# A change to a kernel

A Trainium2 kernel in raw Bass. Each change is traced through the code before it is run; then its result is given, and at the end why.

## The inputs

The reference program's inputs, by name, type and shape:

~~~text
L0_attn_x: float32 [1, 4096, 256]
L0_attn_w_in_local: float32 [768, 256]
L0_attn_b_in_local: float32 [768]
L0_attn_w_out_local: float32 [256, 256]
L0_attn_b_out_local: float32 [256]
L0_attn_w_in_global: float32 [768, 256]
L0_attn_b_in_global: float32 [768]
L0_attn_w_out_global: float32 [256, 256]
L0_attn_b_out_global: float32 [256]
L0_ffn_gate_weight: float32 [32, 256]
L0_ffn_e_score_correction_bias: float32 [32]
L0_ffn_experts_gate_up: float32 [32, 256, 256]
L0_ffn_experts_down: float32 [32, 256, 128]
L0_ffn_shared_gate_w: float32 [256, 256]
L0_ffn_shared_up_w: float32 [256, 256]
L0_ffn_shared_down_w: float32 [256, 256]
~~~

## The kernel

This version passes the check below. Parts that the changes do not touch are left out, as marked.

~~~python
from contextlib import ExitStack
import numpy as np
import concourse.bass as bass
from concourse import mybir
F32 = mybir.dt.float32
I32 = mybir.dt.int32
U32 = mybir.dt.uint32
ALU = mybir.AluOpType
ACT = mybir.ActivationFunctionType
X_AXIS = mybir.AxisListType.X
P = 128
D = 256
KC = D // P
T = 4096
NT = T // P
E = 32
I = 128
SI = 256
TOPK = 6
# ... lines 20 to 29 left out
ROW = D + 2 * E
COL_W, COL_DEST = D, D + E
CAP = P + T
NOWHERE = 2 * T * TOPK
# ... lines 34 to 36 left out
def positive(eng, sem, value):
    if isinstance(value, int) and value <= 0:
        return
    eng.wait_ge(sem, value)
def by_pairs(eng, n, body):
    body(0, 0)
    body(1, 1)
    with eng.Fori(1, n // 2) as pair:
        body(pair * 2, 0)
        body(pair * 2 + 1, 1)
def visits(i, r, n, per):
    return per * (i // n) if isinstance(i, int) else i * (per // n) - (per // n) * r
# ... lines 49 to 52 left out
def pairs_by_two(eng, body, last):
    body(0, 0)
    body(1, 1)
    with eng.Fori(1, NT // 4 - 1) as g:
# ... lines 57 to 60 left out
class Steps:
    def __init__(self, eng, sem):
        self.eng, self.sem, self.base, self.n = eng, sem, 0, 0
# ... lines 64 to 68 left out
    def sync(self):
        self.eng.wait_ge(self.sem, self.base + self.n)
# ... lines 71 to 73 left out
def build(nc, x_in, gate_t, gate_bias, wgu_in, wdn_in, wsg_in, wsu_in, wsd_in,
          wi_l, bi_l, wo_l, bo_l, wi_g, bi_g, wo_g, bo_g, out):
    ctx = ExitStack()
    with ctx:
# ... lines 78 to 81 left out
        rows_dram = nc.dram_tensor("dispatch_rows", [E * CAP, ROW], F32).ap()
        answers_dram = nc.dram_tensor("answers", [T * TOPK, D], F32).ap()
# ... lines 84 to 99 left out
        before = sb("before", [P, P])
# ... lines 101 to 121 left out
        msk = sb("msk", [P, 2, E + 8 - TOPK])
# ... lines 123 to 125 left out
        mrep = sb("mrep", [P, 2, E + 8 - TOPK])
# ... lines 127 to 133 left out
        idx = sb("idx", [P, 4, 8], I32)
# ... lines 135 to 139 left out
        rows = blk
# ... lines 141 to 149 left out
        ans = sb("ans", [P, 2, TOPK * D])
        PARTS = ((0, 4), (4, TOPK))
# ... lines 152 to 173 left out
        qkt = share(4, P)
        ssub = share(HL, SEG)
        pt = share(HL, SEG)
        osb = share(D)
        ot = share(D)
        means = flat[:, TOPK * D * 2 - 2 * 4 * D:]
        vv = sb("vv", [P, 2, D])
        smax = sb("smax", [P, HL])
        nmax = sb("nmax", [P, HL])
        psum_ = sb("psum_", [P, HL])
        prob = sb("prob", [P, HL, SEG])
        rden = sb("rden", [P, HL])
        selt = sb("selt", [NSEG, P])
        glob = sb("glob", [NSEG, D])
        bvb = hsh[:].rearrange("p j s -> p (j s)")[:, 0:2 * KC * NSEG].rearrange("p (k s) -> p k s", k=2 * KC)
        ps = ctx.enter_context(nc.psum_tensor("ps", [P, 8, 512], F32))
        ld_x = [sem(f"ld_x{k}") for k in range(3)]
        ld_gate = sem("ld_gate")
        ld_shared = sem("ld_shared")
        ld_small = sem("ld_small")
        ld_exp = sem("ld_exp")
        padded = sem("padded")
        consts = sem("consts")
        vstep = sem("vector_step")
        vpassed = sem("vector_passed")
        ppassed = sem("pool_passed")
        pstep = sem("pool_step")
        block = ctx.enter_context(nc.Block())
        class RouteSems:
            def __init__(self, n):
                s = lambda name: sem(f"{name}_{n}")
                self.xn = s("rt_xn")
                self.xt = s("rt_xt")
                self.xts = s("rt_xts")
                self.store = [s("rt_store0"), s("rt_store1")]
                self.lg = s("rt_lg")
                self.ex = s("rt_ex")
                self.sel = s("rt_sel")
                self.rk = s("rt_rk")
                self.rkr = s("rt_rkr")
# ... lines 214 to 220 stand in the diff
                    self.sh_h = s("sh_h")
                    self.sh_d = s("sh_d")
                    self.sh_x = s("sh_x")
        class ExpertSems:
            def __init__(self, n):
                self.n = n
                s = lambda name: sem(f"{name}_{n}")
                self.cnt = s("tb_diag")
                self.bc = s("tb_bc")
                self.tab = s("tb_tab")
                self.ld = [s(f"ex_ld{q}") for q in range(4)]
                self.tx = s("ex_tx")
                self.xt = s("ex_xt")
                self.pick = s("ex_pick")
                self.gu = s("ex_gu")
                self.sg = s("ex_sg")
                self.h = s("ex_h")
                self.ht = s("ex_ht")
                self.hts = s("ex_hts")
                self.d = s("ex_d")
                self.y = s("ex_y")
                self.take = s("ex_take")
                self.scat = [s(f"ex_scat{q}") for q in range(4)]
        class CombineSems:
            def __init__(self, n):
                s = lambda name: sem(f"{name}_{n}")
                self.ans = [[s(f"cb_ans{part}_{j}") for j in range(2)] for part in range(2)]
                self.xs = [s(f"cb_xs{q}") for q in range(4)]
                self.gu = s("cb_gu")
                self.sg = s("cb_sg")
                self.h = s("cb_h")
                self.d = s("cb_d")
                self.red = s("cb_red")
                self.part = s("cb_part")
                self.sum = s("cb_sum")
                self.out = s("cb_out")
        class SumSems:
            def __init__(self):
                s = lambda name: sem(f"{name}_0")
                self.ans = [[s(f"cs_ans{part}_{j}") for j in range(2)] for part in range(2)]
# ... lines 261 to 264 left out
        R = [RouteSems(n) for n in range(2)]
# ... lines 266 to 305 left out
                                 ).then_inc(ld_gate, 16)
                if k == 1:
                    sp.dma_start(wsgu[:, :, 0:SI], wsg_in.rearrange("(c p) s -> p c s", p=P)).then_inc(ld_shared, 16)
                    sp.dma_start(wsgu[:, :, SI:2 * SI], wsu_in.rearrange("(c p) s -> p c s", p=P)
                                 ).then_inc(ld_shared, 16)
                    sp.dma_start(wsd[:], wsd_in.rearrange("(c p) d -> p c d", p=P)).then_inc(ld_shared, 16)
        def load_dense(sp):
            for dst, src in ((wil, wi_l), (wol, wo_l), (wig, wi_g), (wog, wo_g)):
                sp.dma_start(dst[:], src.rearrange("(c p) d -> p c d", p=P)).then_inc(ld_small, 16)
            with nc.allow_non_contiguous_dma(reason="biases to partitions, once"):
                sp.dma_start(bil[:], bi_l.rearrange("(c p) -> p c", p=P)).then_inc(ld_small, 16)
                sp.dma_start(big[:], bi_g.rearrange("(c p) -> p c", p=P)).then_inc(ld_small, 16)
            for k, b in enumerate((bo_l, bo_g)):
                sp.dma_start(bout[:, k, :], b.rearrange("(a d) -> a d", a=1).to_broadcast([P, D])
                             ).then_inc(ld_small, 16)
        def load_experts(sp, p):
            assert E == NT
            if isinstance(p, int):
                sp.wait_ge(consts, N_CONST)
            for k in range(2):
                sp.dma_start(rows_dram[bass.ds(p * (2 * CAP) + k * CAP, P), :], padt[:]).then_inc(padded, 16)
            sp.dma_start(wdn[:, bass.ds(p * (2 * D), 2 * D)], wdn_in[:, bass.ds(p * (2 * D), 2 * D)]
                         ).then_inc(ld_exp, 16)
            for c in range(KC):
                part = bass.ds(p * (4 * I), 4 * I)
                sp.dma_start(wgu[:, c, part], wgu_in[c][:, part]).then_inc(ld_exp, 16)
        def sp_route(sp, s, more=None):
            def store(i, j):
                sp.wait_ge(s.xts, i + 1)
                sp.dma_start(xnt_dram[bass.ds(i, 1)].rearrange("a p d -> (a p) d"),
                             xnt[:, j, :]).then_inc(s.store[j], 16)
            def pair(p):
                if more:
                    more(p)
                else:
                    for j in range(2):
                        store(p * 2 + j, j)
            pair(0)
            with sp.Fori(1, NT // 2) as p:
                pair(p)
# ... lines 346 to 352 stand in the diff
                for q in range(4):
                    n = g * 4 + q
                    first = sp.value_load(itab[0:1, bass.ds(n + 2 * P, 1)], min_val=0, max_val=E * CAP - P)
                    if not peeled:
                        sp.wait_ge(s.tx, n - 3)
                        sp.wait_ge(s.pick, n * 2 - 6)
                    sp.dma_start(blk[:, q, :], rows_dram[bass.ds(first, P), :]).then_inc(s.ld[q], 16)
            body(0, True)
            with sp.Fori(1, NB // 4) as g:
                body(g, False)
        def sp_sum(sp, x, s):
            ans_v = answers_dram.rearrange("(n p k) d -> n p (k d)", p=P, k=TOPK)
            def load_answers(i, j):
                positive(sp, s.four, i - 1)
                sp.dma_start(ans[:, j, 0:4 * D], ans_v[bass.ds(i, 1)][:, :, 0:4 * D].rearrange("a p d -> (a p) d")
                             ).then_inc(s.ans[0][j], 16)
                positive(sp, s.five, i - 1)
                positive(sp, s.own, i - 1)
                sp.dma_start(ans[:, j, 4 * D:], ans_v[bass.ds(i, 1)][:, :, 4 * D:].rearrange("a p d -> (a p) d")
                             ).then_inc(s.ans[1][j], 16)
            for q in range(4):
                sp.wait_ge(x.scat[q], 16 * (NB // 4))
            for i in range(2):
                load_answers(i, i)
            with sp.Fori(1, NT // 2) as pair:
                for j in range(2):
                    load_answers(pair * 2 + j, j)
        def sp_combine(sp, x, s, r):
            for j in range(2):
                sp.wait_ge(r.store[j], 16 * (NT // 2))
            ans_v = answers_dram.rearrange("(n p k) d -> n p (k d)", p=P, k=TOPK)
            def load_tokens(i, q):
                sp.dma_start(xs[:, q, 0:D], xnt_dram[bass.ds(i, 1)].rearrange("a p d -> (a p) d")
                             ).then_inc(s.xs[q], 16)
            def load_answers(i, j):
                for k, (a, b) in enumerate(PARTS):
                    positive(sp, s.red, i * 2 - 3 + k)
                    part = slice(a * D, b * D)
                    sp.dma_start(ans[:, j, part], ans_v[bass.ds(i, 1)][:, :, part].rearrange("a p d -> (a p) d")
                                 ).then_inc(s.ans[k][j], 16)
            sp.wait_ge(x.tx, NB)
            sp.wait_ge(x.pick, 2 * NB)
            for q in range(4):
                load_tokens(q, q)
            for q in range(4):
                sp.wait_ge(x.scat[q], 16 * (NB // 4))
            for q in range(2):
                load_answers(q, q % 2)
            with sp.Fori(0, NT // 4 - 1) as g:
                for q in range(4):
                    i = g * 4 + (q + 4)
                    sp.wait_ge(s.gu, i - 3)
                    load_tokens(i, q)
                    load_answers(i - 2, q % 2)
            for q in range(2, 4):
                load_answers(NT - 4 + q, q % 2)
        def make_consts(pool):
            st = Steps(pool, pstep)
            st.did(pool.memset(ones[:], 1.0))
            st.did(pool.memset(sel[:, 2, :], 0.0))
            st.did(pool.memset(gmax[:, :, NG:], FILLER))
            st.did(pool.memset(msk[:, :, E:], FILLER))
            st.did(pool.memset(padt[:, 0:COL_DEST], 0.0))
            st.did(pool.memset(padt[:, COL_DEST:ROW], float(NOWHERE)))
            st.did(pool.memset(seg_mean[:], 0.0))
            st.sync()
            pool.affine_select(out=ident[:], in_=ones[:], compare_op=ALU.is_equal, fill=0.0, base=0,
                               pattern=[[-1, P]], channel_multiplier=1).then_inc(consts, 1)
            pool.affine_select(out=before[:], in_=ones[:], compare_op=ALU.is_gt, fill=0.0, base=0,
                               pattern=[[1, P]], channel_multiplier=-1).then_inc(consts, 1)
            for q in range(4):
                for g in range(2):
                    st.then(pool.memset(seg_mean[g * SEG:(g + 1) * SEG, q, 2 * q + g:2 * q + g + 1], 1.0 / SEG))
            pool.sem_inc(consts, 1)
            def iota(dst, pattern, first, mul):
                pool.iota(dst, pattern=pattern, base=first, channel_multiplier=mul,
                          allow_small_or_imprecise_dtypes=True).then_inc(consts, 1)
            iota(iota_e[:], [[1, E]], 0, 0)
            iota(iota_cap[:], [[CAP, E]], P, 0)
            iota(iota_thr[:], [[P, E]], 0, 0)
            iota(iota_blk[:], [[P, 2]], 0, 1)
# ... lines 434 to 451 stand in the diff
            def step_of(i, k):
                return ((a_s, i + 1), (a_o, i), (a_qk, i + 2), (a_out, i), (a_v, i + 2), (a_pt, i + 1))[k]
            def pair(p, q0):
                pool.wait_ge(s.slots, p + 1)
                pool.wait_ge(s.rx, p + 1)
                pool.sem_inc(s.take, 1)
                for t in range(2):
                    i = p * 2 + (6 + t)
                    for k in range(TOPK):
                        if exists(i):
                            event, value = step_of(i, k)
                            if not isinstance(value, int) or value <= NT:
                                pool.wait_ge(event, value)
                                pool.sem_inc(s.take, 1)
                        q = q0 + t
                        pool.indirect_dma_start(
                            out=rows_dram, out_offset=bass.IndirectOffsetOnAxis(ap=idx[:, q, k:k + 1], axis=0),
                            in_=rows[:, q, :], in_offset=None).then_inc(s.scat[q], 16)
            with pool.Fori(0, 6) as g:
                pair(g * 2, 0)
                pair(g * 2 + 1, 2)
            for p in range(12, NT // 2):
                pair(p, 2 * (p % 2))
        def pool_experts(pool, s):
            with pool.Fori(0, NB // 4) as g:
                for q in range(4):
                    pool.wait_ge(s.y, g * 4 + (q + 1))
                    pool.sem_inc(s.take, 1)
                    pool.indirect_dma_start(
                        out=answers_dram, out_offset=bass.IndirectOffsetOnAxis(ap=didx[:, q:q + 1], axis=0),
                        in_=yb[:, q, :], in_offset=None, bounds_check=T * TOPK - 1,
                        oob_is_err=False).then_inc(s.scat[q], 16)
        def pool_combine(pool, s):
            def body(i, j):
                for k, sums in enumerate((two_sums[j][:, 0, :], two_sums[j][:, 1, :], third_sum[j])):
                    pool.wait_ge(s.red, i * 2 + (1 if k < 2 else 2))
                    if k:
                        pool.wait_ge(s.part, i * 3 + k)
                    pool.sem_inc(ppassed, 1)
                    pool.tensor_tensor(xtile(i), xtile(i), sums, ALU.add).then_inc(s.part, 1)
# ... lines 492 to 547 left out
            def body(p, k):
                transposed(p + 1, 1 - k)
                positive(pe, s.rkr, p)
                pe_route_rk(pe, s, p, VO)
                for t in range(2):
                    pe_shared_dn(pe, s, p * 2 + t, t)
                gate_up(p + 1)
# ... lines 555 to 566 left out
        def pe_experts(pe, s):
            now = [pe.alloc_register(f"expert_now{j}_{s.n}") for j in range(2)]
            old = [pe.alloc_register(f"expert_old{j}_{s.n}") for j in range(2)]
# ... lines 570 to 580 left out
            def step(n, q, m=None):
                j = q % 2
                if m is None or n < NB:
                    e = pe.snap(now[j], min_val=0, max_val=E - 1)
                    pe.wait_ge(s.xt, n + 1)
                    for c in range(KC):
                        g = mm(ps[:, GU + j, 0:2 * I], xbt[:, j, c * P:(c + 1) * P],
                               wgu[:, c, bass.ds(e * (2 * I), 2 * I)], start=(c == 0), stop=(c == KC - 1))
                    g.then_inc(s.gu, 1)
                if m is None or n + 1 < NB:
                    pe.reg_mov(old[1 - j], now[1 - j])
                    pe.reg_load(now[1 - j], itab[0:1, bass.ds(n + 1, 1)])
                elif n + 1 == NB:
                    pe.reg_mov(old[1 - j], now[1 - j])
                if m is None or n >= 2:
# ... lines 596 to 598 left out
                    mm(ps[:, DN + j, 0:D], hbt[:, j, :], wdn[:, bass.ds(e2 * D, D)]).then_inc(s.d, 1)
# ... lines 600 to 607 left out
        def pe_experts_run(pe, s):
# ... lines 609 to 611 left out
            with pe.Fori(1, NB // 4 - 1) as g:
# ... lines 613 to 616 left out
        def pe_combine(pe, s):
# ... lines 618 to 636 left out
            with pe.Fori(1, NT // 4) as g:
# ... lines 638 to 641 left out
        def pe_sum(pe, s):
            def body(i, q):
                j = q % 2
                pe.wait_ge(s.ans[0][j], 16 + visits(i, j, 2, 16))
                positive(pe, s.sum, i - 3)
                for k in range(4):
                    m = mm(ps[:, 2 + q, 0:D], ident[:], ans[:, j, k * D:(k + 1) * D], start=(k == 0), stop=False)
                m.then_inc(s.four, 1)
                pe.wait_ge(s.ans[1][j], 16 + visits(i, j, 2, 16))
                mm(ps[:, 2 + q, 0:D], ident[:], ans[:, j, 4 * D:5 * D], start=False).then_inc(s.five, 1)
            for i in range(4):
                body(i, i)
            with pe.Fori(1, NT // 4) as g:
                for q in range(4):
                    body(g * 4 + q, q)
        def pe_means(pe):
            out_ = ps[:].rearrange("p b n -> p (b n)")
            with pe.Fori(0, NT // 4) as g:
                for q in range(4):
                    pe.wait_ge(m_xn, g * 4 + (q + 1))
                    pe.sem_inc(m_passed, 1)
                    mm(out_[0:8, bass.ds(g * D, D)], seg_mean[:, q, :], rows[:, q, 0:D],
# ... lines 664 to 742 left out
        def pe_mix(pe, i, j):
            pe.wait_ge(a_pts, i + 1)
            pe.wait_ge(a_vs, i + 1)
            pe.sem_inc(a_passed, 1)
# ... lines 747 to 753 left out
        def pe_attend(pe, i, j, between):
# ... lines 755 to 784 left out
            pe.sem_inc(a_passed, 1)
# ... lines 786 to 793 left out
            def body(p, k):
                def first():
                    if pair_exists(p - 2):
                        pe.wait_ge(s.ex, p - 1)
                    pe_route_t(pe, s, p * 2 - 2, 2 * (1 - k))
                def ranks():
                    if pair_exists(p - 2):
                        pe.wait_ge(a_ex, min(p * 2 + 2, NT) if isinstance(p, int) else p * 2 + 2)
                        pe_route_rk(pe, s, p - 2, RK_ATTEND)
                def second():
                    pe_route_lg(pe, s, p * 2 - 2, 2 * (1 - k))
                    pe_route_t(pe, s, p * 2 - 1, 2 * (1 - k) + 1)
                def before_prob():
                    ranks()
                    if pair_exists(p - 1):
                        second()
                odd = {}
                odd["before prob"] = before_prob
                if pair_exists(p - 1):
                    odd["after v"] = first
                    odd["last"] = lambda: pe_route_lg(pe, s, p * 2 - 1, 2 * (1 - k) + 1)
                if pair_exists(p - 3):
                    pe.wait_ge(s.rkr, p - 2)
                if pair_exists(p):
                    pe_attend(pe, p * 2, 0, {})
                    pe_attend(pe, p * 2 + 1, 1, odd)
                else:
                    if p == NT // 2:
                        pe_mix(pe, NT - 1, 1)
                        pe_out(pe, NT - 1)
                    ranks()
                    if pair_exists(p - 1):
                        first()
                        second()
                        odd["last"]()
            pe_t2(pe, 0)
            pe_qk(pe, 0)
            pe_v(pe, 0)
            pe_t2(pe, 1)
            pairs_by_two(pe, body, NT // 2 + 2)
        def act_route_xt(act, s, i, q):
            j = q % 2
            act.wait_ge(s.xt, i + 1)
            if s is R[0]:
                positive(act, s.sh_gu, i - 1)
            else:
                positive(act, s.store[j], visits(i, j, 2, 16))
            act.copy(xnt[:, j, :], ps[:, RT, 0:D]).then_inc(s.xts, 1)
        def act_route_ex(act, s, p):
            act.wait_ge(s.lg, p + 1)
# ... lines 844 to 852 stand in the diff
            def transposed(p, k):
                if pair_exists(p):
                    for t in range(2):
                        act_route_xt(act, s, p * 2 + t, 2 * k + t)
                    act_route_ex(act, s, p)
            def shared(p):
                for t in range(2):
                    act.wait_ge(s.sh_gu, p * 2 + t + 1)
                    positive(act, s.sh_h, p * 2 + t - 1)
                    act.activation(ssg[:, t, :], ps[:, SHARED_GU + t, 0:SI], ACT.Silu).then_inc(s.sh_sg, 1)
            def body(p, k):
                shared(p)
                transposed(p + 1, 1 - k)
                act_route_rows(act, s, p, k)
            transposed(0, 0)
            pairs_by_two(act, body, NT // 2)
        def act_experts(act, s):
            def xt_copy(n, j):
                act.wait_ge(s.tx, n + 1)
                positive(act, s.gu, n - 1)
                act.copy(xbt[:, j, :], ps[:, TX + j, 0:D]).then_inc(s.xt, 1)
            def step(n, j, m=None):
                if m is None or n < NB:
                    act.wait_ge(s.gu, n + 1)
                    positive(act, s.h, n - 1)
                    act.activation(sg[:, j, :], ps[:, GU + j, 0:I], ACT.Silu).then_inc(s.sg, 1)
                if m is None or n >= 1:
                    act.wait_ge(s.ht, n)
                    positive(act, s.d, n - 2)
                    act.copy(hbt[:, 1 - j, :], ps[:, HT + 1 - j, 0:P]).then_inc(s.hts, 1)
                if m is None or n + 2 < NB:
                    xt_copy(n + 2, j)
            xt_copy(0, 0)
            xt_copy(1, 1)
            step(0, 0, m=0)
            step(1, 1, m=0)
            step(2, 0, m=0)
            step(3, 1, m=0)
            with act.Fori(2, NB // 2 - 1) as pair:
                step(pair * 2, 0)
# ... lines 893 to 896 left out
            def body(i, j):
                act.wait_ge(s.gu, i + 1)
                positive(act, s.h, i - 1)
                act.activation(ssg[:, j, :], ps[:, j, 0:SI], ACT.Silu).then_inc(s.sg, 1)
# ... lines 901 to 920 left out
        def act_heads(act, i):
# ... lines 922 to 924 left out
            act.copy(selt[:].rearrange("s (g t) -> s g t", g=2),
                     ident[0:NSEG, bass.ds(i * 2, 2)].unsqueeze(2).to_broadcast([NSEG, 2, SEG])
# ... lines 927 to 960 left out
            def body(p, k):
                even, odd = {}, {}
                if pair_exists(p - 2):
                    even["first"] = lambda: act_route_ex(act, s, p - 2)
                if pair_exists(p - 1):
                    odd["after v"] = lambda: act_route_xt(act, s, p * 2 - 2, 2 * (1 - k))
                def last():
                    if pair_exists(p - 1):
                        act_route_xt(act, s, p * 2 - 1, 2 * (1 - k) + 1)
                    if pair_exists(p - 2):
                        act_route_rows(act, s, p - 2, k)
                odd["last"] = last
                if pair_exists(p):
                    act_attend(act, p * 2, 0, even)
                    act_attend(act, p * 2 + 1, 1, odd)
                else:
                    act_route_ex(act, s, p - 2)
                    if p == NT // 2:
                        act_prob(act, NT - 1)
                        act_heads(act, NT - 1)
                        for t in range(2):
                            act_route_xt(act, s, p * 2 - 2 + t, 2 * (1 - k) + t)
                    act_route_rows(act, s, p - 2, k)
# ... lines 984 to 994 left out
        def newton(st, y, a, b, steps):
            v = nc.vector
            for _ in range(steps):
# ... lines 998 to 1000 left out
        def xtile(i):
            return xres[:, bass.ds(i, 1), :].rearrange("p a d -> p (a d)")
        def mean_of(i):
            return mv[:, bass.ds(i, 1), 0:1].rearrange("p a b -> p (a b)")
        def v_statistics(v, st, i, n, steps=3):
            st.sync()
            v.sem_inc(vpassed, 1)
# ... lines 1008 to 1010 left out
            v.sem_inc(vpassed, 1)
# ... lines 1012 to 1022 left out
        def v_route_groups(v, st, s, p):
            def both(f):
                st.sync()
                v.sem_inc(vpassed, 1)
                for t in range(2):
                    st.did(f(t))
            v.wait_ge(s.ex, p + 1)
            st.then(v.tensor_scalar(ex[:], ex[:], 1.0, None, ALU.add))
            st.then(v.reciprocal(sc[:], ex[:]))
            st.then(v.tensor_tensor(sfc[:], sc[:], gbias[:].unsqueeze(1).to_broadcast([P, 2, E]), ALU.add))
            st.did(v.tensor_reduce(gmax[:, :, 0:NG], sfc[:].rearrange("p t (g e) -> p t g e", g=NG), X_AXIS, ALU.max))
            both(lambda t: v.max(out=gtop[:, t, :], in_=gmax[:, t, 0:NG]))
            st.sync()
            st.did(v.memset(gtop[:, :, TOPG:], FILLER))
            both(lambda t: v.match_replace(out=grep[:, t, :], in_to_replace=gtop[:, t, :], in_values=gmax[:, t, :],
                                           imm_value=CHOSEN))
            st.sync()
            for t in range(2):
                st.did(v.scalar_tensor_tensor(
                    out=msk[:, t, 0:E].rearrange("p (g e) -> p g e", g=NG),
                    in0=grep[:, t, 0:NG].unsqueeze(2).to_broadcast([P, NG, GS]), scalar=CHOSEN,
                    in1=sfc[:, t, :].rearrange("p (g e) -> p g e", g=NG), op0=ALU.is_equal, op1=ALU.mult))
        def v_route_six(v, st, s, p):
            def both(f):
                st.sync()
                v.sem_inc(vpassed, 1)
                for t in range(2):
                    st.did(f(t))
            both(lambda t: v.max(out=t8[:, t, :], in_=msk[:, t, 0:E]))
            st.sync()
            st.did(v.memset(t8[:, :, TOPK:], FILLER))
            both(lambda t: v.match_replace(out=mrep[:, t, :], in_to_replace=t8[:, t, :], in_values=msk[:, t, :],
                                           imm_value=CHOSEN))
            st.sync()
            v.tensor_scalar(sel[:, 0:2, :], mrep[:, :, 0:E], CHOSEN, None, ALU.is_equal).then_inc(s.sel, 1)
        def v_route_ranks(v, st, s, p, bank):
            v.wait_ge(s.rk, p + 1)
            st.then(v.tensor_tensor(slot[:], ps[:, bank, RK0:RK0 + 2 * E].rearrange("p (t e) -> p t e", t=2),
                                    base[:].unsqueeze(1).to_broadcast([P, 2, E]), ALU.add))
            v.tensor_tensor(base[:], ps[:, bank, RK0 + 2 * E:RK0 + 3 * E], base[:], ALU.add).then_inc(s.rkr, 1)
        def v_route_weights(v, st, s, p, k):
            two = slice(2 * k, 2 * k + 2)
            v.wait_ge(s.sel, p + 1)
            st.did(v.tensor_tensor(cw[:], sc[:], sel[:, 0:2, :], ALU.mult))
# ... lines 1067 to 1074 stand in the diff
                                       tok6[:, bass.ds(p * 2 + t, 1)], None, ALU.add))
            st.sync()
            st.then(v.tensor_scalar(csum[:, 1, :], csum[:, 0, :], 1e-20, None, ALU.add))
            st.then(v.reciprocal(csum[:, 2, :], csum[:, 1, :]))
            st.did(v.scalar_tensor_tensor(out=rows[:, two, COL_W:COL_W + E], in0=cw[:], scalar=SCALE * HALF,
                                          in1=csum[:, 2, :].unsqueeze(2).to_broadcast([P, 2, E]),
                                          op0=ALU.mult, op1=ALU.mult))
        def v_route_slots(v, st, s, p, k):
            v.wait_ge(s.rkr, p + 1)
            st.then(v.tensor_tensor(slotm[:], sel[:, 0:2, :], slot[:], ALU.mult))
            v.sem_inc(vpassed, 1)
            for t in range(2):
                m = v.max(out=idx[:, 2 * k + t, :], in_=slotm[:, t, :])
            m.then_inc(s.slots, 1)
        def v_pairs(v, st, body, last, steps):
            body(0, 0)
            body(1, 1)
            start = st.base + st.n
            with v.Fori(1, NT // 4 - 1) as g:
                st.rebase(g * steps + (start - steps))
                for k in range(2):
                    body(g * 2 + k, k)
                assert st.n == steps, (st.n, steps)
            st.rebase(start + (NT // 4 - 2) * steps)
            for p in range(NT // 2 - 2, last):
                body(p, p % 2)
        ROUTE_STEPS = 27
        def v_route(v, st, s):
            st.then(v.tensor_copy(base[:], iota_cap[:]))
            def statistics(p):
                if pair_exists(p):
                    v_statistics(v, st, p * 2, 4)
            def hidden(p):
                for t in range(2):
                    v.wait_ge(s.sh_sg, p * 2 + t + 1)
                    positive(v, s.sh_d, p * 2 + t - 1)
                    v.tensor_tensor(hsh[:, t, :], ssg[:, t, :], ps[:, SHARED_GU + t, SI:2 * SI],
                                    ALU.mult).then_inc(s.sh_h, 1)
            def add_shared(p):
                for t in range(2):
                    v.wait_ge(s.sh_d, p * 2 + t + 1)
                    v.scalar_tensor_tensor(out=xtile(p * 2 + t), in0=ps[:, SHARED_DN + t, 0:D], scalar=HALF,
                                           in1=xtile(p * 2 + t), op0=ALU.mult, op1=ALU.add).then_inc(s.sh_x, 1)
            def body(p, k):
                if pair_exists(p + 1):
                    v_norm(v, s, p + 1, 1 - k, 2 - 2 * k)
                v_route_groups(v, st, s, p)
                v_route_six(v, st, s, p)
                hidden(p)
                v_route_ranks(v, st, s, p, VO)
                v_route_weights(v, st, s, p, k)
                v_route_slots(v, st, s, p, k)
                add_shared(p)
                if isinstance(p, int) and p < 2:
                    v.wait_ge(ld_x[p + 1], 16)
                if k == 0:
                    statistics(p + 2)
# ... lines 1132 to 1136 left out
        def v_table(v, st, r, s):
# ... lines 1138 to 1166 left out
            v.sem_inc(s.cnt, 1)
# ... lines 1168 to 1172 left out
            v.sem_inc(s.tab, 1)
        def v_experts(v, st, s):
            start = st.base + st.n
            st.rebase(start)
            def pick(n, q):
# ... lines 1178 to 1180 left out
                for k, (col, out_) in enumerate(((COL_W, wcol), (COL_DEST, dcol))):
                    v.scalar_tensor_tensor(
                        out=picked[:, k, :], in0=iota_e[:], scalar=etab[:, bass.ds(n, 1)],
                        in1=blk[:, q, col:col + E], op0=ALU.is_equal, op1=ALU.mult,
                        accum_out=out_[:, q:q + 1]).then_inc(s.pick, 1)
            def step(n, q, m=None):
# ... lines 1187 to 1194 left out
                if m is None or n >= 2:
                    k = (q + 2) % 4
                    positive(v, s.scat[k],
                             16 * ((n - 2) // 4) if isinstance(n, int) else n * 4 - (8 + 4 * k))
                    st.did(v.tensor_tensor(didx[:, k:k + 1], dcol[:, k:k + 1], skip[:, bass.ds(n - 2, 1)], ALU.add))
# ... lines 1200 to 1209 left out
            with v.Fori(1, NB // 4 - 1) as g:
# ... lines 1211 to 1216 left out
        def v_sum(v, st, s):
            def own(i, j):
                v.wait_ge(s.ans[1][j], 16 + visits(i, j, 2, 16))
                v.tensor_tensor(xtile(i), ans[:, j, 5 * D:], xtile(i), ALU.add).then_inc(s.own, 1)
            def stats_of(i):
                v.wait_ge(s.sum, i + 1)
                st.sync()
                v.sem_inc(vpassed, 1)
                st.did(v.bn_stats(stats[:], xtile(i)))
            def finish_stats(i, q):
                st.sync()
                v.sem_inc(vpassed, 1)
                st.did(v.bn_aggr(mv4[:, q, :], stats[:]))
                if q == 3:
                    st.sync()
                    st.did(v.tensor_copy(mv[:, bass.ds(i - 3, 4), :], mv4[:]))
# ... lines 1233 to 1236 left out
            def body(i, q):
                if exists(i - 2):
                    stats_of(i - 2)
                own(i, q % 2)
                if exists(i - 2):
                    finish_stats(i - 2, (q + 2) % 4)
                if exists(i - 1):
                    final(i - 1, (q + 3) % 4)
# ... lines 1245 to 1248 left out
            with v.Fori(1, NT // 4) as g:
# ... lines 1250 to 1258 left out
        def v_combine(v, st, s):
# ... lines 1260 to 1268 left out
            def body(i, q):
                j = q % 2
                if exists(i + 1):
                    hidden(i + 1, 1 - j)
                v.wait_ge(s.ans[0][j], 16 + visits(i, j, 2, 16))
                positive(v, s.part, i * 3 - 4)
                a = ans[:, j, :].rearrange("p (k d) -> p k d", k=TOPK)
                v.tensor_tensor(two_sums[j], a[:, 0:2, :], a[:, 2:4, :], ALU.add).then_inc(s.red, 1)
                v.wait_ge(s.ans[1][j], 16 + visits(i, j, 2, 16))
                positive(v, s.part, i * 3 - 3)
                v.tensor_tensor(third_sum[j], a[:, 4, :], a[:, 5, :], ALU.add).then_inc(s.red, 1)
                if exists(i - 1):
                    final(i - 1, (q + 3) % 4)
# ... lines 1282 to 1284 left out
            with v.Fori(1, NT // 4 - 1) as g:
# ... lines 1286 to 1290 left out
        def v_means(v, st):
            st.sync()
            inverse_root(st, mv[:, :, 1], rstd[:], newt[:, 0, :], newt[:, 1, :])
            def body(i, q):
                positive(v, m_mm, i - 3)
                v.tensor_scalar(rows[:, q, 0:D], xtile(i), mean_of(i), rstd[:, bass.ds(i, 1)],
                                ALU.subtract, ALU.mult).then_inc(m_xn, 1)
            for q in range(4):
                body(q, q)
            with v.Fori(1, NT // 4) as g:
                for q in range(4):
                    body(g * 4 + q, q)
        def v_global(v, st):
# ... lines 1304 to 1311 left out
            v.sem_inc(g_v, 1)
# ... lines 1313 to 1337 left out
        def v_xn2(v, i):
            positive(v, a_xt, i)
            v.tensor_scalar(xn2, xtile(i), mean_of(i), rstd[:, bass.ds(i, 1)],
# ... lines 1341 to 1366 left out
            def body(p, k):
                even, odd = {}, {}
                def statistics():
                    v.wait_ge(a_x2, p * 2)
                    v_statistics(v, st, p * 2 - 2, 2, 1)
                def normed():
                    st.sync()
                    newton(st, rstd4[:, 0:2], newt[:, 0, 0:2], newt[:, 1, 0:2], 2)
                    v_norm(v, s, p - 1, 1 - k, 0)
                if pair_exists(p - 1):
                    even["last"] = statistics
                if pair_exists(p - 2):
                    even["after max"] = lambda: v_route_groups(v, st, s, p - 2)
                    odd["after prob"] = lambda: v_route_ranks(v, st, s, p - 2, RK_ATTEND)
                    def slots():
                        v_route_weights(v, st, s, p - 2, k)
                        v_route_slots(v, st, s, p - 2, k)
                    odd["last"] = slots
                def middle():
                    if pair_exists(p - 1):
                        normed()
                    if pair_exists(p - 2):
                        v_route_six(v, st, s, p - 2)
                odd["after max"] = middle
                if pair_exists(p):
                    v_attend(v, st, p * 2, even)
                    v_attend(v, st, p * 2 + 1, odd)
                else:
                    v_route_groups(v, st, s, p - 2)
                    v_route_six(v, st, s, p - 2)
                    if p == NT // 2:
                        v_out(v, NT - 1)
                        statistics()
                        normed()
                    v_route_ranks(v, st, s, p - 2, RK_ATTEND)
                    v_route_weights(v, st, s, p - 2, k)
                    v_route_slots(v, st, s, p - 2, k)
            st.then(v.tensor_copy(base[:], iota_cap[:]))
            v_xn2(v, 0)
            v_xn2(v, 1)
            v_xn2(v, 2)
            v_pairs(v, st, body, NT // 2 + 2, 2 * (ROUTE_STEPS + 16 + 4))
        out_tiles = out.rearrange("b (n p) d -> p (b n) d", p=P)
        @block.sync
        def _(sp):
            load_inputs(sp)
            def more(p):
                if isinstance(p, int):
                    load_dense(sp)
                load_experts(sp, p)
            sp_route(sp, R[0], more)
            sp_experts(sp, R[0], X[0])
            sp_sum(sp, X[0], C0)
            sp_route(sp, R[1])
            sp_experts(sp, R[1], X[1])
            sp_combine(sp, X[1], C1, R[1])
# ... lines 1423 to 1429 stand in the diff
            pool_combine(pool, C1)
        @block.tensor
        def _(pe):
            pe.wait_ge(consts, N_CONST)
            pe.wait_ge(ld_gate, 32)
            pe_route(pe, R[0])
            pe.wait_ge(ld_small, N_SMALL)
            pe_table(pe, X[0])
            pe_experts_run(pe, X[0])
            pe_sum(pe, C0)
            pe_means(pe)
            pe_global(pe)
            pe.wait_ge(g_v, 7)
            pe_pass_b(pe, R[1])
            pe_table(pe, X[1])
            pe_experts_run(pe, X[1])
            pe_combine(pe, C1)
        @block.scalar
        def _(act):
            act.wait_ge(consts, N_CONST)
            act.activation(sg[:, 0, 0:1], ones[:, 0:1], ACT.Exp)
            act_route(act, R[0])
            act_experts(act, X[0])
            act.wait_ge(ld_small, N_SMALL)
            act_global(act)
            act.wait_ge(g_v, 7)
            act_pass_b(act, R[1])
            act_experts(act, X[1])
            act_combine(act, C1)
            for k in range(4):
                n = NT // 4
                act.wait_ge(C1.sum, (k + 1) * n)
                act.dma_start(out_tiles[:, k * n:(k + 1) * n, :],
                              xres[:, k * n:(k + 1) * n, :]).then_inc(C1.out, 16)
            act.wait_ge(C1.out, 64)
        @block.vector
        def _(v):
            st = Steps(v, vstep)
            v.wait_ge(consts, N_CONST)
            v_route(v, st, R[0])
            v_table(v, st, R[0], X[0])
# ... lines 1471 to 1475 left out
            v_pass_b(v, st, R[1])
            v_table(v, st, R[1], X[1])
# ... lines 1478 to 1510 left out
~~~

## The check

Each version is built for the chip and then run in the instruction-level simulator with its race detector on. The run must end, and the outputs must be finite and agree with the reference within bounds. A version can fail by a data race, a semaphore race, a deadlock, NaN or inf, wrong values, a read of memory that it has not written, or a refusal by the build. The simulator fills memory that was never written with NaN and refuses most reads of bytes that still belong to an earlier tile. The race detector takes semaphore waits and drains, with what follows from them, as order. Queue order serves between TensorE's matmuls and transposes, except in the row-tile case below; on another engine it does not order a compute instruction's write after an earlier compute instruction's read, whatever the distance. It also counts as data races, when nothing orders them, two engines on one PSUM bank and 32-partition quadrant, reads included; two matmuls from different row tiles of one tiling mode into one bank and quadrant; and two Pool instructions in which different Q7 cores both read or both write the same 16 partitions, the cores being counted from each operand's start partition. A wait on an engine's compute instruction covers its earlier compute instructions. Most reads of SBUF or PSUM bytes last written under another tensor's name are refused, padding included.

## Change 1, to the kernel above

~~~diff
--- before.py
+++ after.py
@@ -214,7 +214,11 @@
                 self.rx = s("rt_rx")
                 self.slots = s("rt_slots")
                 self.take = s("rt_take")
-                self.scat = [s(f"rt_scat{q}") for q in range(4)]
+                if n:
+                    self.scat = [s(f"rt_scat{q}") for q in range(4)]
+                    self.third = None
+                else:
+                    self.third = [[s(f"rt_third{c}_{q}") for q in range(4)] for c in range(3)]
                 if n == 0:
                     self.sh_gu = s("sh_gu")
                     self.sh_sg = s("sh_sg")
@@ -346,7 +350,11 @@
         def sp_experts(sp, r, s):
             sp.wait_ge(s.tab, 1)
             for q in range(4):
-                sp.wait_ge(r.scat[q], 16 * TOPK * (NT // 4))
+                if r.third:
+                    for c in range(3):
+                        sp.wait_ge(r.third[c][q], 32 * (NT // 4))
+                else:
+                    sp.wait_ge(r.scat[q], 16 * TOPK * (NT // 4))
             sp.wait_ge(padded, 16 * E)
             sp.wait_ge(ld_small, N_SMALL)
             def body(g, peeled):
@@ -434,18 +442,24 @@
             iota(tok6[:], [[TOPK * P, NT]], -1, TOPK)
             iota(magic[:], [[0, 1]], MAGIC, 0)
         N_CONST = 9
-        def pool_route(pool, s):
+        def pool_route_thirds(pool, s):
             def body(g, q0):
                 p = g * 2 + q0 // 2
                 pool.wait_ge(s.slots, p + 1)
                 pool.wait_ge(s.rx, p + 1)
                 pool.sem_inc(s.take, 1)
                 for q in (q0, q0 + 1):
-                    for k in range(TOPK):
-                        pool.indirect_dma_start(
-                            out=rows_dram, out_offset=bass.IndirectOffsetOnAxis(ap=idx[:, q, k:k + 1], axis=0),
-                            in_=rows[:, q, :], in_offset=None).then_inc(s.scat[q], 16)
-            with pool.Fori(0, NT // 4) as g:
+                    for c in range(3):
+                        back = 3 * q + c - 2
+                        positive(pool, s.third[back % 3][back // 3 % 4], 32 * (g + 1) if back >= 0 else 32 * g)
+                        pool.sem_inc(s.take, 1)
+                        for k in (2 * c, 2 * c + 1):
+                            pool.indirect_dma_start(
+                                out=rows_dram, out_offset=bass.IndirectOffsetOnAxis(ap=idx[:, q, k:k + 1], axis=0),
+                                in_=rows[:, q, :], in_offset=None).then_inc(s.third[c][q], 16)
+            body(0, 0)
+            body(0, 2)
+            with pool.Fori(1, NT // 4) as g:
                 body(g, 0)
                 body(g, 2)
         def pool_route_paced(pool, s):
@@ -844,9 +858,15 @@
             positive(act, s.sel, p)
             act.activation(ex[:], ps[:, RT, LG0:LG0 + 2 * E].rearrange("p (t e) -> p t e", t=2),
                            ACT.Exp, scale=-1.0).then_inc(s.ex, 1)
+        def rows_left(eng, s, p, k):
+            for q in (2 * k, 2 * k + 1):
+                if s.third:
+                    for c in range(3):
+                        positive(eng, s.third[c][q], visits(p, k, 2, 32))
+                else:
+                    positive(eng, s.scat[q], visits(p, k, 2, 16 * TOPK))
         def act_route_rows(act, s, p, k):
-            for q in (2 * k, 2 * k + 1):
-                positive(act, s.scat[q], visits(p, k, 2, 16 * TOPK))
+            rows_left(act, s, p, k)
             act.wait_ge(s.xn, p * 2 + 2)
             act.copy(rows[:, 2 * k:2 * k + 2, 0:D], xn[:, 2 * k:2 * k + 2, :]).then_inc(s.rx, 1)
         def act_route(act, s):
@@ -1067,8 +1087,7 @@
             for t in range(2):
                 st.did(v.tensor_tensor_scan(nth[:, t, :], ones[:, 0:E], sel[:, t, :], 0.0, ALU.mult, ALU.add))
             st.sync()
-            for q in (2 * k, 2 * k + 1):
-                positive(v, s.scat[q], visits(p, k, 2, 16 * TOPK))
+            rows_left(v, s, p, k)
             st.did(v.tensor_reduce(csum[:, 0, :], cw[:], X_AXIS, ALU.add))
             for t in range(2):
                 st.did(v.tensor_scalar(rows[:, 2 * k + t, COL_DEST:ROW], nth[:, t, :],
@@ -1423,7 +1442,7 @@
         @block.gpsimd
         def _(pool):
             make_consts(pool)
-            pool_route(pool, R[0])
+            pool_route_thirds(pool, R[0])
             pool_experts(pool, X[0])
             pool_route_paced(pool, R[1])
             pool_experts(pool, X[1])
~~~

### Trace

1. Hunks in order.
 - RouteSems: for n = 0 the four `scat` semaphores become twelve, `third[c][q]`, c in 0..2 and q in 0..3. For n = 1 `scat` stays and `third = None`.
 - `sp_experts`: the final wait is over `third[c][q]` at `32 * (NT // 4)` for a route that has thirds, else the old one.
 - `pool_route` becomes `pool_route_thirds`: scatters of `rows[:, q, :]` through `idx[:, q, k]` into `rows_dram`, in three chunks of two, each chunk behind a wait on the chunk two back; trip 0 is peeled.
 - `rows_left` is new, used in `act_route_rows` (guards `rows[..., 0:D]`).
 - `v_route_weights` uses `rows_left` (guards `rows[..., D:ROW]` and, further on, `idx`).
 - The Pool block calls the new name.

2. Construction. `R = [RouteSems(n) for n in range(2)]`, so R[0] has only `third` and R[1] only `scat`. Does a printed line still ask R[0] for `scat`? `sp_experts(sp, R[0], X[0])` tests `r.third`; a non-empty list is true. `act_route_rows` and `v_route_weights` go through `rows_left`, which tests `s.third`. `pool_route_paced` uses `s.scat` and is called only with R[1]. `sp_sum` and `sp_combine` use `x.scat` of the expert semaphores, and `sp_combine` uses `r.store`. `v_table(v, st, R[0], X[0])` takes R[0], but its body is mostly left out; no printed line of it names `scat`. Names such as `rt_third0_0_0` collide with nothing printed.

3. Semaphore supply. The growth is 12 − 4 = 8. The printed counts are 13 at the top, 17·2 + 5 = 39 for the routes, 22·2 = 44 for the experts, 16 for combine and at least four for sum, plus the `a_`, `m_` and `g_` names whose declarations are left out. That is about 116 plus some tens, against the 256 on the core that the Trainium skill gives in its overview, of which some are reserved. Eight more likely leaves room on the printed evidence.

4. The index of the chunk two back. Chunk L = 3q + c runs over 0..11, and `back = 3 * q + c - 2` runs over −2..9.
 - q=0, c=0: back = −2. Python gives −2 % 3 = 1 and −2 // 3 = −1, then −1 % 4 = 3: `third[1][3]`, chunk 10 of the previous trip. Value 32g.
 - q=0, c=1: back = −1: `third[2][3]`, chunk 11 of the previous trip. Value 32g.
 - q=0, c=2: back = 0: `third[0][0]`, 32(g+1).
 - q=1, c=0: back = 1: `third[1][0]`, 32(g+1).
 - q=2, c=0: back = 4: `third[1][1]`, issued in the `body(g, 0)` half.
 - q=3, c=2: back = 9: `third[0][3]`.
 Every wait names a chunk already issued on the Pool queue, so no wait looks forward.

5. Values by trip. Each visit puts two DMAs of 16 on one semaphore, 32. Trip 0: for back < 0 the value is `32 * 0`, which `positive` drops because g is the int 0; for back ≥ 0 it is 32, reached by the two DMAs of this trip. Trip 4: chunk 0 waits `third[1][3] >= 128`, and four visits (0..3) have given 128; chunk 2 waits `third[0][0] >= 160`, five visits, 160. Trip 7: back < 0 waits for 224, seven visits; back ≥ 0 for 256. The last total is 8·32 = 256, exactly SP's `32 * (NT // 4)` with NT = 32. Had g not been peeled, the expression 32·g would only have waited for 0, so the peeling is harmless.

6. Can two DMAs on one semaphore meet a wait early? The DMA page of the Trainium skill warns that two DMAs in flight on one semaphore can fill a count meant for the first alone. Here no wait asks for 16 of the 32: each asks for a multiple of 32, which needs both DMAs complete and all earlier visits too. The danger would be a third DMA on the semaphore before the wait has passed. For the Pool, the next increment of `third[c][q]` is one trip later, behind the Pool's own wait on it two chunks on. Chunks 10 and 11 are covered by chunks 0 and 1 of the next trip. The semaphore never has two visits open at once.

7. Act's and Vector's waits on the same semaphores. `visits(p, k, 2, 32)` gives 32·(p // 2) for an int and 16p − 16k for an expression. p=0, 1: 0, dropped. p=2, k=0: 32. p=9, k=1: 144 − 16 = 128 = 32·4. p=31 is not reached: pairs run to NT//2 − 1 = 15, where 32·7 = 224. Visit p // 2 of slots 2k and 2k+1 is the one about to be filled, so the count is all earlier visits.
 Could an increment of visit p // 2 arrive while Act or Vector still waits? The Pool issues it only after `pool.wait_ge(s.slots, p + 1)` and `pool.wait_ge(s.rx, p + 1)`. `s.rx` comes from the copy after Act's six waits, and `s.slots` from the `v.max` in `v_route_slots`, after `v_route_weights` and its six waits. Both waiters are therefore ahead of the new increments. No semaphore race follows.

8. Buffers. `rows[:, q, :]` is read by six DMAs, k = 0..5, spread over c = 0, 1, 2. `rows_left` waits on all three c for both q, so no reader is missed before Act's copy into columns 0:D or Vector's writes to COL_W and COL_DEST. Is `idx[:, 2k + t, :]` also covered? It is written later on Vector, in `v_route_slots`, after the same waits in `v_route_weights`; a finished DMA has used its offsets.
 After the route, SP loads into `blk`, the same storage as `rows`, and reads `rows_dram`. It waits for all twelve semaphores at 256 first, covering all 6·32 scatters. Scatters still open against each other are a subset of the overlap the old loop allowed, and the destinations are distinct slots.

9. Deadlock. The Pool waits on `slots`, `rx` and older DMAs. Vector and Act for pair p wait on scatters of pair p − 2 only. With p=2, they need visit 0 of slots 0 and 1, issued by `body(0, 0)`, whose own waits are `slots >= 1` and `rx >= 1` and chunks 0..3. Chunks 4 and 5 are issued there as well, and their completion needs no later Pool instruction. No cycle arises.

10. Neighbours. `pool.sem_inc(s.take, 1)` now runs 13 times per body, and no printed line waits on `take`. On Pool, Vector and Act the added waits stand before `sem_inc`, `tensor_reduce` or `copy`; runs of consecutive waits already exist on those queues. They add no `st.did`, so the step count ROUTE_STEPS = 27 is untouched. `32 * (g + 1)` puts an int to the left of a loop expression; printed lines use `g * 4` and `16 + visits(...)`. This is the one form without a printed precedent, and only a build error could come of it.

11. Weighing. The riskiest new access is the pair of scatters sharing one `third[c][q]` while Vector and Act rewrite `rows` and `idx`. It is closed by full multiples of 32 on all three c in `rows_left`, with `slots` and `rx` holding back the next increments. What remains is left-out code that might name R[0]'s `scat`, and the int-times-expression form. The forecast is that the change passes.

Verdict before the run: it passes the check (chance of passing: 91 in 100).

### Result

The version passed the check. It also gave the right result on a Trainium2 chip.

## Why change 1 passed

A near version failed with a semaphore race:

~~~text
SemaphoreRace: Pool (I-764) waits for semaphore $126 rt_scat0_0 >= 32, which can be met by Pool (I-752) (incremented it to 16), Pool (I-755) (incremented it to 32) and also by Pool (I-759) (incremented it to 48), Pool (I-762) (incremented it to 64): on hardware the wait may pass after either.
~~~

From that version to this one (the hunks that bear on the fault; 3 others are left out):

~~~diff
--- before.py
+++ after.py
@@ -215,5 +215,9 @@
                 self.slots = s("rt_slots")
                 self.take = s("rt_take")
-                self.scat = [s(f"rt_scat{q}") for q in range(4)]
+                if n:
+                    self.scat = [s(f"rt_scat{q}") for q in range(4)]
+                    self.third = None
+                else:
+                    self.third = [[s(f"rt_third{c}_{q}") for q in range(4)] for c in range(3)]
                 if n == 0:
                     self.sh_gu = s("sh_gu")
@@ -435,9 +443,5 @@
             iota(magic[:], [[0, 1]], MAGIC, 0)
         N_CONST = 9
-        def pool_route_landed(pool, s):
-            def landed(g, q, k):
-                t, k = (0, k - 3) if k >= 3 else (1, k + 3)
-                q, g = (q - t) % 4, g - (1 if t > q else 0)
-                positive(pool, s.scat[q], g * (16 * TOPK) + 16 * (k + 1))
+        def pool_route_thirds(pool, s):
             def body(g, q0):
                 p = g * 2 + q0 // 2
@@ -446,11 +450,12 @@
                 pool.sem_inc(s.take, 1)
                 for q in (q0, q0 + 1):
-                    for k in range(TOPK):
-                        if k % 2 == 0:
-                            landed(g, q, k)
-                            pool.sem_inc(s.take, 1)
-                        pool.indirect_dma_start(
-                            out=rows_dram, out_offset=bass.IndirectOffsetOnAxis(ap=idx[:, q, k:k + 1], axis=0),
-                            in_=rows[:, q, :], in_offset=None).then_inc(s.scat[q], 16)
+                    for c in range(3):
+                        back = 3 * q + c - 2
+                        positive(pool, s.third[back % 3][back // 3 % 4], 32 * (g + 1) if back >= 0 else 32 * g)
+                        pool.sem_inc(s.take, 1)
+                        for k in (2 * c, 2 * c + 1):
+                            pool.indirect_dma_start(
+                                out=rows_dram, out_offset=bass.IndirectOffsetOnAxis(ap=idx[:, q, k:k + 1], axis=0),
+                                in_=rows[:, q, :], in_offset=None).then_inc(s.third[c][q], 16)
             body(0, 0)
             body(0, 2)
@@ -854,7 +859,13 @@
             act.activation(ex[:], ps[:, RT, LG0:LG0 + 2 * E].rearrange("p (t e) -> p t e", t=2),
                            ACT.Exp, scale=-1.0).then_inc(s.ex, 1)
+        def rows_left(eng, s, p, k):
+            for q in (2 * k, 2 * k + 1):
+                if s.third:
+                    for c in range(3):
+                        positive(eng, s.third[c][q], visits(p, k, 2, 32))
+                else:
+                    positive(eng, s.scat[q], visits(p, k, 2, 16 * TOPK))
         def act_route_rows(act, s, p, k):
-            for q in (2 * k, 2 * k + 1):
-                positive(act, s.scat[q], visits(p, k, 2, 16 * TOPK))
+            rows_left(act, s, p, k)
             act.wait_ge(s.xn, p * 2 + 2)
             act.copy(rows[:, 2 * k:2 * k + 2, 0:D], xn[:, 2 * k:2 * k + 2, :]).then_inc(s.rx, 1)
~~~

The easiest place to break is the Pool's wait on scatters two chunks back, made while later ones are in flight.

In the near version all six scatters of a tile add 16 to one `s.scat[q]`, and `landed` waits for a count partway through them. At k = 4 of tile 0, `g * (16 * TOPK) + 16 * (k + 1)`, with the remapped k = 1, gives 32. By then k = 0, 1 (I-752, I-755) and k = 2, 3 (I-759, I-762) have all been issued on `rt_scat0_0`. The message says 32 may come from either pair. The DMA page agrees: DMAs finish independently, and only the full count shows that all data landed.

Here `.then_inc(s.third[c][q], 16)` gives each chunk of two its own semaphore. The wait of `32 * (g + 1)`, or `32 * g` for the previous trip, is everything issued on it so far. The next increment of it comes one trip later, behind that wait on the Pool queue. Act's and Vector's waits in `rows_left` are for all earlier visits, and `s.rx` and `s.slots` hold back the next increments until they have passed. The passing kernel had no such wait on the Pool: every wait on R[0]'s `scat` was for whole visits of 16 * TOPK.

The trace in hindsight. The forecast was right. Step 6 decided it, with step 7 for Act and Vector: each wait takes the whole count issued on its semaphore.

Step 10 is false in "now runs 13 times per body": `pool.sem_inc(s.take, 1)` runs once, then once for each of 2 tiles × 3 chunks, so 7 times per body and 14 per trip. Nothing rests on it.

The recounts in steps 3 to 5 and 7 hold: 116 printed semaphores, chunks 0 to 11, waits of 128 and 160 in trip 4, and 256 at the end.

Step 2 rested partly on the left-out body of `v_table`, step 3 on undeclared names and step 10 on the unseen handling of `32 * (g + 1)`. The run settles all three doubts.

To carry over. When a wait is added for some of the DMAs in flight, check that every increment on that semaphore which its value does not count is ordered after the wait or after the increments that it counts; otherwise give the group its own semaphore, or wait for the whole count issued on the shared one.
